# A change to a kernel

A Trainium2 kernel in raw Bass. Each change is traced through the code before it is run; then its result is given, and at the end why.

## The inputs

From the reference program:

~~~python
kernel_name = 'mk_prb_d1_jaxref_r4_fb2474'
_drawn_inputs = setup_inputs
def setup_inputs(seed: int=0):
    np.random.seed(seed)
    _w = jnp.asarray
    def _L0_attn_setup():
        import jax, jax.numpy as jnp
        import numpy as np
        B, S, E = (2, 512, 256)
        H, D = (16, 64)
        def _attention(q, k, v):
            dtype = q.dtype
            logits = jnp.einsum('bqhd,bkhd->bhqk', q.astype(jnp.float32), k.astype(jnp.float32))
            logits = logits / jnp.sqrt(jnp.float32(q.shape[-1]))
            mask = jnp.tril(jnp.ones((q.shape[1], q.shape[1]), dtype=jnp.bool_))
            neg = jnp.asarray(-0.7 * jnp.finfo(logits.dtype).max, dtype=logits.dtype)
            logits = jnp.where(mask, logits, neg)
            probs = jax.nn.softmax(logits, axis=-1).astype(dtype)
            return jnp.einsum('bhqk,bkhd->bqhd', probs, v)
        key = jax.random.key(seed)
        k1, k2, k3 = jax.random.split(key, 3)
        x = jax.random.normal(k1, (B, S, E), dtype=jnp.float32)
        w_qkv = jax.random.normal(k2, (E, H, 3 * D), dtype=jnp.float32) * 0.01
        w_out = jax.random.normal(k3, (H, D, E), dtype=jnp.float32) * 0.01
        return {'x': x, 'w_qkv': w_qkv, 'w_out': w_out}
    _L0_attn_in = _L0_attn_setup()
    def _L0_ffn_setup():
        import jax, jax.numpy as jnp
        import numpy as np
        E = 8
        K = 2
        CAP_FACTOR = 1.0
        key = jax.random.key(seed)
        k0, k1, k2, k3 = jax.random.split(key, 4)
        B, S, M, H = (4, 512, 256, 1024)
        x = jax.random.normal(k0, (B, S, M), jnp.float32)
        wg = jax.random.normal(k1, (M, E), jnp.float32) * 0.02
        w1 = jax.random.normal(k2, (E, M, H), jnp.float32) * 0.02
        b1 = jnp.zeros((E, H), jnp.float32)
        w2 = jax.random.normal(k3, (E, H, M), jnp.float32) * 0.02
        b2 = jnp.zeros((E, M), jnp.float32)
        return {'x': x, 'wg': wg, 'w1': w1, 'b1': b1, 'w2': w2, 'b2': b2}
    _L0_ffn_in = _L0_ffn_setup()
    _d = {'L0_attn_x': _L0_attn_in['x'], 'L0_attn_w_qkv': _L0_attn_in['w_qkv'], 'L0_attn_w_out': _L0_attn_in['w_out'], 'L0_ffn_wg': _L0_ffn_in['wg'], 'L0_ffn_w1': _L0_ffn_in['w1'], 'L0_ffn_b1': _L0_ffn_in['b1'], 'L0_ffn_w2': _L0_ffn_in['w2'], 'L0_ffn_b2': _L0_ffn_in['b2']}
    _x0 = _d['L0_attn_x']
    _d['L0_attn_x'] = jax.random.normal(jax.random.fold_in(jax.random.key(seed), 1), (8, 1024, 256), dtype=_x0.dtype)
    del _x0
    return _d
def setup_inputs(seed=0):
    import zlib
    import numpy as np
    out = dict(_drawn_inputs(seed))
    spreads = {'L0_ffn_b1': (0.0, 0.308), 'L0_ffn_b2': (0.0, 0.1)}
    factors = {'L0_attn_w_qkv': 8.0, 'L0_attn_w_out': 8.0}
    for name, (base, spread) in spreads.items():
        noise = np.random.default_rng([zlib.crc32(name.encode()), seed]).standard_normal(out[name].shape)
        drawn = base * np.exp(spread * noise) if base else spread * noise
        out[name] = jnp.asarray(drawn.astype(out[name].dtype))
    for name, factor in factors.items():
        out[name] = (out[name] * factor).astype(out[name].dtype)
    return out
~~~

## The kernel

This version passes the check below. Parts that the changes do not touch are left out, as marked.

~~~python
from contextlib import ExitStack
import numpy as np
import concourse.bass as bass
from concourse import mybir
F32, F32R, BF16 = mybir.dt.float32, mybir.dt.float32r, mybir.dt.bfloat16
U32 = mybir.dt.uint32
ALU, ACT, AX = mybir.AluOpType, mybir.ActivationFunctionType, mybir.AxisListType
P = 128
BATCH, SEQ, MODEL = 8, 1024, 256
TOKENS = BATCH * SEQ
TILES = TOKENS // P
MC = MODEL // P
HEADS, HDIM = 16, 64
PAIRS = HEADS // 2
QT = SEQ // P
# ... lines 16 to 22 left out
class Count:
    def __init__(self, sem, per, start=0):
        self.sem, self.per, self.start = sem, per, start
    def at(self, n, k):
        return n * self.per + (self.start + k)
# ... lines 28 to 47 left out
def layernorm_and_router(nc, k, x, wg, xn_dram, logits):
    UT = 4
    UNITS = TILES // UT
# ... lines 51 to 55 left out
    with ExitStack() as c:
        sb = lambda n, s, d=F32: c.enter_context(nc.sbuf_tensor(n, s, d))
        ps = lambda n, s: c.enter_context(nc.psum_tensor(n, s, F32))
        sem = lambda n: c.enter_context(nc.semaphore(n))
# ... lines 60 to 78 left out
        back, kept = Count(sem("s_gt"), 1), Count(sem("s_gtc"), 1)
# ... lines 80 to 102 left out
        def _(e):
# ... lines 104 to 116 left out
            def invert(n):
                ts = of_pair(n)
                e.wait_ge(rooted.sem, rooted.at(n, 1))
                e.reciprocal(guess[:], root[:, ts]).then_inc(refine.sem, 1)
# ... lines 121 to 123 left out
                e.scalar_tensor_tensor(sq[:], mv[:, ts, 1], EPS, sq[:], ALU.add, ALU.mult).then_inc(refine.sem, 1)
                e.wait_ge(refine.sem, refine.at(n, 3))
                e.tensor_scalar(sq[:], sq[:], -0.5, 1.5, ALU.mult, ALU.add).then_inc(refine.sem, 1)
# ... lines 127 to 145 left out
        def _(e):
# ... lines 147 to 158 left out
            def keep(u):
                e.wait_ge(back.sem, back.at(u, 1))
# ... lines 161 to 174 left out
        def _(e):
# ... lines 176 to 195 left out
            def turn(u):
# ... lines 197 to 199 left out
                e.transpose(pG[u % 2][:].rearrange("p t c -> p (t c)"), lT[u % 2][:], k["ident"][:]).then_inc(back.sem, 1)
# ... lines 201 to 210 left out
def route(nc, k, logits, pick, slot_token, prefetch, biases, round_first):
    E = EXPERTS
    SLOT_TILES = SLOTS // P
    with ExitStack() as c:
        sb = lambda n, s, d=F32: c.enter_context(nc.sbuf_tensor(n, s, d))
        sem = lambda n: c.enter_context(nc.semaphore(n))
# ... lines 217 to 228 left out
        GT = 2
        GROUPS, MARKS, RING = TILES // GT, GT * TOPK, 4
        column = sb("column", [P, MARKS, P])
        slot_low = sb("slot_low", [P, TILES, TOPK])
        slot_high = sb("slot_high", [P, TILES, TOPK])
# ... lines 234 to 236 left out
        pD, pN = (c.enter_context(nc.psum_tensor(n, [P, TOPK, E, TILES], F32)) for n in ("pD", "pN"))
# ... lines 238 to 251 left out
        def _(e):
            small = {"allow_small_or_imprecise_dtypes": True}
            e.iota(ramp[:], [[0, TILES], [-1, E]], base=E, channel_multiplier=0, **small).then_inc(s_iota, 1)
            e.iota(column[:], [[0, MARKS], [1, P]], base=0, channel_multiplier=0, **small)
            e.iota(token[:], [[P, TILES]], base=0, channel_multiplier=1, **small).then_inc(s_iota, 1)
            biases(e)
        @block.vector
        def _(e):
# ... lines 260 to 268 left out
            chain(e.tensor_reduce(tot[:], ex[:], AX.X, ALU.add))
            chain(e.reciprocal(mx[:], tot[:]))
            chain(e.tensor_tensor(score[:], ex[:], wide(mx[:]), ALU.mult))
            e.wait_ge(s_iota, 1)
            for j in range(TOPK):
# ... lines 274 to 278 left out
                if j == 0:
                    e.wait_ge(s_hot, 1)
                    chain(e.scalar_tensor_tensor(score[:], hot[:, j], -4.0, score[:], ALU.mult, ALU.add))
            chain(e.tensor_tensor(tot[:], top[:, 0, :], top[:, 1, :], ALU.add))
            chain(e.reciprocal(mx[:], tot[:]))
# ... lines 284 to 286 left out
            for j in range(TOPK):
                for x in range(E):
                    init = 0.0 if j == 0 else run[:, 0, x, TILES - 1:TILES]
                    ins = e.tensor_tensor_scan(run[:, j, x, :], pN[:, j, x, :], zeros[:], init, ALU.add, ALU.add)
                chain(ins)
            chain(e.tensor_tensor(rank[:], run[:], pD[:], ALU.add))
# ... lines 293 to 295 left out
            chain(e.tensor_reduce(pos[:], rank[:].rearrange("p j e t -> p j t e"), AX.X, ALU.add))
            chain(e.tensor_scalar(val[:], pos[:], float(CAP), None, ALU.is_lt))
            chain(e.tensor_tensor(pos[:], pos[:], val[:], ALU.mult))
            chain(e.scalar_tensor_tensor(col[:], down[:], -float(CAP), pos[:], ALU.mult, ALU.add))
            row = pick[:, :, 0:TOPK].rearrange("p t j -> p j t")
            chain(e.tensor_scalar(row, col[:], float(E * CAP), None, ALU.add))
# ... lines 302 to 306 left out
            chain(e.scalar_tensor_tensor(high[:], high[:], 1.0, val[:], ALU.add, ALU.mult))
            chain(e.tensor_scalar(slot_high[:].rearrange("p t j -> p j t"), high[:], 1.0, None, ALU.subtract))
            def marks(i, first):
                for b in range(RING):
# ... lines 311 to 314 left out
                    for slot, at, done_ in ((slot_high, at_high, high_), (slot_low, at_low, low_)):
                        e.tensor_tensor(at[b][:], column[:], slot[:, bass.ds(g * GT, GT), :].rearrange("p t (j o) -> p (t j) o", o=1).to_broadcast([P, MARKS, P]),
# ... lines 317 to 324 left out
        def _(e):
# ... lines 326 to 329 left out
            def puts(i, first):
                for b in range(RING):
# ... lines 332 to 337 left out
                    for t in range(GT):
                        ms = slice(t * TOPK, (t + 1) * TOPK)
                        ins = e.activation(put[b][:, ms, :], at_high[b][:, ms, :], ACT.Copy,
                                           scale=token[:, bass.ds(g * GT + t, 1)])
# ... lines 342 to 346 left out
        def _(e):
# ... lines 348 to 354 left out
            def add(i, first, last):
# ... lines 356 to 363 left out
            add(0, True, False)
            with e.Fori(1, GROUPS // RING - 1) as i:
                add(i, False, False)
            add(GROUPS // RING - 1, False, True)
def weight_loads(nc, ctx, w1, b1, w2):
    sb = lambda n, s, d=F32: ctx.enter_context(nc.sbuf_tensor(n, s, d))
    t = {"w1r": sb("w1r", [P, MC, HIDDEN]), "w2r": sb("w2r", [P, HC, MODEL]), "b1r": sb("b1r", [EXPERTS * HC, P]),
         "w1h0": sb("w1h0", [P, MC, HIDDEN], F32R), "w2h0": sb("w2h0", [P, HC, MODEL], F32R),
         "rows": ctx.enter_context(nc.sbuf_tensor("rows", [P, 1], U32)),
         **{n: ctx.enter_context(nc.semaphore(n)) for n in ("s_wload", "s_b1", "s_whi", "s_rows")}}
# ... lines 374 to 381 left out
    def biases(e):
        e.iota(t["rows"][:], [[0, 1]], base=0, channel_multiplier=1).then_inc(t["s_rows"], 1)
        e.wait_ge(t["s_rows"], 1)
        e.indirect_dma_start(t["b1r"][:], None, b1.rearrange("e (h p) -> (e h) p", p=P),
                             bass.IndirectOffsetOnAxis(ap=t["rows"][0:EXPERTS * HC, 0:1], axis=0)).then_inc(t["s_b1"], 16)
    return t, first, biases, round_first
class Start:
    TILES = QT + 1
    def __init__(self, nc, ctx, w_qkv, xn_dram):
        sb = lambda n, s, d=F32: ctx.enter_context(nc.sbuf_tensor(n, s, d))
        sem = lambda n: ctx.enter_context(nc.semaphore(n))
# ... lines 393 to 398 left out
        self.pr = [sb(f"pr{i}", [P, SEQ]) for i in range(-(-self.TILES // self.per))]
# ... lines 400 to 406 left out
        self.s_w, self.s_whi, self.s_wlo, self.s_late = (sem(f"s_start_{n}") for n in ("w", "whi", "wlo", "late"))
        self.s_xn = [sem(f"s_start_xn{i}") for i in range(len(self.pr))]
        self.s_yst = [sem(f"s_yst{i}") for i in range(4)]
    def load(self, e):
# ... lines 411 to 413 left out
        for i, room in enumerate(self.pr):
            n = min(self.per, self.TILES - self.per * i)
# ... lines 416 to 435 left out
def experts(nc, k, xn_dram, slot_token, raw, w1, w2, b2, y_dram, start_of_next):
# ... lines 437 to 439 left out
    GT = GS // P
    with ExitStack() as c:
        sb = lambda n, s, d=F32: c.enter_context(nc.sbuf_tensor(n, s, d))
        ps = lambda n, s: c.enter_context(nc.psum_tensor(n, s, F32))
        sem = lambda n: c.enter_context(nc.semaphore(n))
# ... lines 445 to 466 left out
        wlo = Count(sem("s_wlo"), 2)
# ... lines 468 to 491 left out
        def _(e):
            def load_w(x, q):
                e.dma_start(w1r[:], row(w1v, x).rearrange("e p c h -> (e p) c h")).then_inc(wload.sem, 16)
                e.dma_start(w2r[:], row(w2v, x).rearrange("e p c h -> (e p) c h")).then_inc(wload.sem, 16)
                e.dma_start(b2c[q][:], row(b2, x).to_broadcast([P, MODEL])).then_inc(wload.sem, 16)
            e.dma_start(b2c[0][:], b2[0:1].to_broadcast([P, MODEL])).then_inc(wload.sem, 16)
            def body(i, first, last):
                for par in range(2):
                    x = 2 * i + par
                    for g in range(PER):
                        sg, q = PER * x + g, g % 2
                        if g == 0 and not (last and par == 1):
                            e.wait_ge(wlo.sem, wlo.at(x, 2))
# ... lines 505 to 514 left out
                            load_w(x + 1, 1 - par)
                        if last and par == 1 and g == 1:
                            start_of_next.load(e)
                        for t in range(GT):
                            if first and par == 0 and g == 0:
                                continue
# ... lines 521 to 563 left out
        def _(e):
            def rows(sg, half, q, first=False):
# ... lines 566 to 573 left out
            def up(sg, par, q, hc, first):
# ... lines 575 to 579 left out
                ws = slice(hc * P, (hc + 1) * P)
# ... lines 581 to 587 left out
            def down(sg, par, q, t, first):
# ... lines 589 to 592 left out
                ts_ = slice(t * P, (t + 1) * P)
# ... lines 594 to 600 left out
            rows(0, 0, 0, True)
            e.wait_ge(s_b1c0, 1)
            def body(i, first, last):
                for par in range(2):
                    x = 2 * i + par
                    for g in range(PER):
                        sg = PER * x + g
                        start = first and par == 0 and g == 0
                        for hc in range(HC):
                            if g == 0 and hc == 0:
                                e.wait_ge(wlo.sem, wlo.at(x, 1))
                            up(sg, par, g % 2, hc, start)
                            if hc == 2 and not (last and par == 1 and g == PER - 1):
                                rows(sg + 1, i * PER + (par * PER + g + 1) // 2, (g + 1) % 2)
                            if g == 1 and hc == 1:
                                e.wait_ge(wlo.sem, wlo.at(x, 2))
# ... lines 617 to 623 left out
        def _(e):
            def rows(sg, q, first=False):
# ... lines 626 to 633 left out
            rows(0, 0, True)
            def body(i, first, last):
                for par in range(2):
# ... lines 637 to 640 left out
                    for g in range(PER):
                        sg, q = PER * x + g, g % 2
                        start = first and par == 0 and g == 0
                        for hc in range(HC):
# ... lines 645 to 652 left out
                            if hc == 2 and not (last and par == 1 and g == PER - 1):
                                rows(sg + 1, (g + 1) % 2, start)
            loop(e, body)
        @block.vector
        def _(e):
            def rows(sg, q):
# ... lines 659 to 662 left out
            def split(x, q, j):
                raw, hi, lo = ((w1r, w1h[q], w1l[q]), (w2r, w2h[q], w2l[q]))[j]
                e.wait_ge(whi.sem, whi.at(x, j + 1))
                e.tensor_tensor(lo[:], raw[:], hi[:].bitcast(F32), ALU.subtract).then_inc(wlo.sem, 1)
            def down(sg, par, t, first):
# ... lines 668 to 672 left out
                e.tensor_tensor(yb[t][:], pY[t % 2][:], b2c[par][:], ALU.add).then_inc(yv.sem, 1)
            split(0, 0, 0)
            split(0, 0, 1)
            rows(0, 0)
            def body(i, first, last):
                for par in range(2):
                    x = 2 * i + par
                    for g in range(PER):
                        sg, q = PER * x + g, g % 2
                        start = first and par == 0 and g == 0
                        for hc in range(HC):
# ... lines 684 to 686 left out
                            if hc == 2 and not (last and par == 1 and g == PER - 1):
                                rows(sg + 1, (g + 1) % 2)
# ... lines 689 to 695 left out
def attention_and_sum(nc, k, x, xn_dram, w_qkv, w_out, pick, y_dram, out, start):
    UNITS = BATCH * PAIRS
    HALF = 512
    HT = HALF // P
    GQ = 2 * P
    GROUPS = SEQ // GQ
    AHEAD = Start.TILES
    VW = 4 * HDIM
    BL = 32
    QUARTERS = P // BL
    ROUNDS = [(3, 2), (4, 1), (5, 0), (6,), (7,)]
# ... lines 707 to 712 stand in the diff
    OFFSET = {3: 0, 2: HALF, 4: 0, 1: HALF + 2 * P, 5: 0, 0: HALF + 2 * P, 6: 0, 7: 0}
    width = lambda i: (i + 1) * P
    multiplied_width = {0: 2 * P, 4: 6 * P}
    room = lambda n, i: (len(ROUNDS) * n + ROUND_OF[i]) % RING
    column = lambda n, i, h: 4 * room(n, i) + 2 * ROUNDS[ROUND_OF[i]].index(i) + h
# ... lines 718 to 742 stand in the diff
    def run_at(n, s):
        for j, (later, step) in enumerate(RUN_STEP):
# ... lines 745 to 759 stand in the diff
    class Pieces:
        def __init__(self, sem_, own):
            self.sem, self.value, at = sem_, {}, 0
            for n in range(-1, UNITS + 1):
                for _, p in pieces(n):
                    at += own(p)
                    self.value[n, p] = at
        def at(self, n, name):
            return self.value[n, name]
    with ExitStack() as c:
        sb = lambda n, s, d=F32: c.enter_context(nc.sbuf_tensor(n, s, d))
        ps = lambda n, s: c.enter_context(nc.psum_tensor(n, s, F32))
        sem = lambda n: c.enter_context(nc.semaphore(n))
        two = lambda f: [f(i) for i in range(2)]
        qh, ql = (sb(n, [P, SEQ], F32R) for n in ("qh", "ql"))
        kh, kl = ([two(lambda i: sb(f"{n}f{i}", [P, HALF], F32R)), [sb(f"{n}s", [P, HALF], F32R)] * 2] for n in ("kh", "kl"))
        vv = two(lambda i: sb(f"vv{i}", [P, QT, VW]))
        pT = [sb(f"pT{g}", [P, 2, 2 * g + 2, GQ]) for g in range(GROUPS)]
        sq = {g: sb(f"squares{g}", [P, QUARTERS, 4, 2 * g + 2, BL]) for g in (2, 3)}
        wide = {g: pT[g][:].rearrange("p h k q -> p (h k q)").rearrange("p (a x r) -> p a x r", x=4, a=QUARTERS) for g in (2, 3)}
        pr = start.pr + [sb(f"pr{i}", [P, SEQ]) for i in range(len(start.pr), 2 * RING)]
        negm, rsum, rinv = (sb(n, [P, 4 * RING]) for n in ("negm", "rsum", "rinv"))
        late = start.late
        oh, ol = (sb(f"o{n}", [P, 2 * GQ], F32R) for n in "hl")
        xnh, xnl = (sb(f"xn{n}", [P, 2 * QT, MC, P], F32R) for n in "hl")
# ... lines 785 to 787 left out
        res = sb("res", [P, QT, MODEL])
        yg = two(lambda j: sb(f"yg{j}", [P, MODEL]))
        sel = sb("sel", [P, 4], U32)
        S = two(lambda i: ps(f"S{i}", [P, SEQ]))
        O = ps("O", [P, 2 * GQ])
        banks = [ps(f"W{i}", [P, HALF])[:] for i in range(3)]
        work_bank = lambda name: banks[BANK_OF.get(name, 0)]
# ... lines 795 to 804 left out
        with ExitStack() as pre:
# ... lines 806 to 808 left out
            raw_xn = [pr[t // CT][:, t % CT * MODEL:(t % CT + 1) * MODEL] for t in range(AHEAD)]
# ... lines 810 to 815 left out
            def _(e):
                for t in range(AHEAD):
# ... lines 818 to 824 left out
            def _(e):
                for t in range(AHEAD):
# ... lines 827 to 829 left out
            def _(e):
                for t in range(AHEAD):
                    e.wait_ge(s_hi, t + 1)
                    e.tensor_tensor(flat(xnl[:, t]), bank[t % 4][:, 0:MODEL], flat(xnh[:, t]).bitcast(F32),
                                    ALU.subtract).then_inc(s_lo, 1)
            @block.gpsimd
            def _(e):
# ... lines 837 to 846 stand in the diff
        act = Pieces(sem("s_act"), by_act)
        dve = Pieces(sem("s_dve"), by_dve)
        wload, wvload = Count(sem("s_wload_a"), 32), Count(sem("s_wvload"), 32)
        wscaled = Count(sem("s_wscaled"), 1)
        whi, wlo = (Count(sem(f"s_{n}_a"), MC) for n in ("whi", "wlo"))
# ... lines 852 to 857 left out
        summed = Count(sem("s_summed"), 1)
        block = c.enter_context(nc.Block())
        back = lambda n, s, d: (n, s - d) if s >= d else (n - 1, s - d + STEPS)
# ... lines 861 to 866 stand in the diff
        @block.sync
        def _(e):
            def load_w(m):
                for c_ in range(MC):
                    e.dma_start(wr[:, 2 * c_:2 * c_ + 2], wv[m % PAIRS][:, c_, :, 0:2 * HDIM]).then_inc(wload.sem, 16)
            def load_wv(m):
                for c_ in range(MC):
                    e.dma_start(wvr[:, c_], wvv[m % (PAIRS // 2)][:, c_, :, 2 * HDIM:]).then_inc(wvload.sem, 16)
            def place(n, g):
# ... lines 876 to 882 stand in the diff
                e.wait_ge(dve.sem, dve.at((b + 1) * PAIRS, f"o{g}"))
                e.dma_start(outv[:, b, 2 * g:2 * g + 2], res[:, 2 * g:2 * g + 2]).then_inc(stored[g].sem, 16)
            def refill(b, g):
                if b > 0:
                    e.wait_ge(stored[g].sem, stored[g].at(b - 1, 16))
                e.dma_start(res[:, 2 * g:2 * g + 2], xv[:, b, 2 * g:2 * g + 2]).then_inc(rload[g].sem, 16)
            load_w(1)
            load_wv(1)
            for n in range(UNITS):
                b, u = n // PAIRS, n % PAIRS
                if n + AHEAD < TILES:
                    if n > 0:
                        e.wait_ge(filled.sem, filled.at(n - 1, "xn"))
                    e.dma_start(xnt[:], xnv[n + AHEAD]).then_inc(xload.sem, 16)
                if n == 0:
# ... lines 898 to 916 stand in the diff
                    e.wait_ge(wvlo.sem, wvlo.at(n // 2, MC))
                    load_wv(n // 2 + 2)
                if b > 0 and u == 0:
                    store(b - 1, 3)
                    refill(b, 3)
            for g in range(GROUPS):
                store(BATCH - 1, g)
            for g in range(GROUPS):
                e.wait_ge(stored[g].sem, stored[g].at(BATCH - 1, 16))
        @block.tensor
# ... lines 927 to 935 stand in the diff
                    for ws, xs in ((wh, xnh), (wh, xnl), (wl, xnh)):
                        ins = e.matmul(W, ws[:, 2 * m + of_k], xs[:, t0:t0 + HT, m, :],
                                       start=(i == 0), stop=(i == 3 * MC - 1))
                        i += 1
                return ins
            def values_of(n, name):
# ... lines 942 to 945 left out
                t0 = (2 * pair // PAIRS) % 2 * QT + 2 * i
                for t in range(2):
                    terms = [(xs, ws, m) for m in range(MC) for xs, ws in ((xnh, wvh), (xnh, wvl), (xnl, wvh))]
                    for j, (xs, ws, m) in enumerate(terms):
                        ins = e.matmul(W[:, t * VW:(t + 1) * VW], xs[:, t0 + t, m, :], ws[:, m, :],
                                       start=(j == 0), stop=(j == len(terms) - 1))
                return ins
            def turn_xn(n):
                W = work_bank("xn")
# ... lines 955 to 958 left out
            def out_project(n, name):
                W, g, of = work_bank(name), int(name[1]), n - 1
                if of == 0 and g == 0:
                    e.wait_ge(s_wolo, 1)
                e.wait_ge(olo.sem, olo.at(of, RUN_OF[g] + 1))
                for t in range(2):
                    ts_ = slice(g % 2 * GQ + t * P, g % 2 * GQ + (t + 1) * P)
                    for i, (os_, ws) in enumerate(((oh, woh), (oh, wol), (ol, woh))):
                        ins = e.matmul(W[:, t * MODEL:(t + 1) * MODEL], os_[:, ts_], ws[:, of % PAIRS, :],
                                       start=(i == 0), stop=(i == 2))
                return ins
# ... lines 970 to 976 stand in the diff
                        ins = e.transpose(W[:, at * P:(at + 1) * P], room_of(unit, i, h)[:, cols], k["ident"][:])
                        at += 1
                return ins
            def work(n, name):
                same = [(m, p) for m in (n - 1, n) if m >= -1 for _, p in pieces(m) if BANK_OF.get(p, 0) == BANK_OF[name]]
                same = same[:same.index((n, name))]
                if same:
                    m, p = same[-1]
                    if by_act(p):
                        e.wait_ge(act.sem, act.at(m, p))
                    if by_dve(p):
                        e.wait_ge(dve.sem, dve.at(m, p))
                if name[0] == "p":
                    ins = project(n, name)
                elif name[0] == "v":
                    ins = values_of(n, name)
                elif name == "xn":
                    ins = turn_xn(n)
                elif name[0] == "t":
                    ins = turn_p(n, name)
                else:
                    ins = out_project(n, name)
# ... lines 999 to 1007 stand in the diff
                for i in ROUNDS[r]:
                    off, w = OFFSET[i], multiplied_width.get(i, width(i))
                    for f in range(-(-w // HALF)):
                        cols = min(HALF, w - f * HALF)
                        for j, (t, u) in enumerate(terms):
                            for h in range(2):
                                hs = slice(h * HDIM, (h + 1) * HDIM)
                                ins = e.matmul(S[h][:, off + f * HALF:off + f * HALF + cols], t[hs, i * P:(i + 1) * P],
                                               u[f][n % 2][hs, 0:cols], start=(j == 0), stop=(j == len(terms) - 1))
                                if (f + 1) * HALF >= w and j == len(terms) - 1:
                                    ins.then_inc(score.sem, 1)
            def values(n, j):
                groups = RUN_GROUPS[j]
# ... lines 1021 to 1027 stand in the diff
                            e.wait_ge(act.sem, act.at(m, name))
                        else:
                            e.wait_ge(dve.sem, dve.at(m, name))
                if j == 0:
                    e.wait_ge(act.sem, act.at(n // 2 * 2 - 1, "v1"))
                    if n > 0:
                        e.wait_ge(olo.sem, olo.at(n - 1, RUNS))
                else:
                    e.wait_ge(act.sem, act.at(n // 2 * 2, "v1"))
                    e.wait_ge(olo.sem, olo.at(n, j))
                for g in groups:
                    KT, o0 = 2 * g + 2, g % 2 * GQ
                    for kt in range(KT):
                        a = P if kt == KT - 1 else 0
                        for h in range(2):
                            hs = slice(h * HDIM, (h + 1) * HDIM)
                            vs = slice(n % 2 * P + h * HDIM, n % 2 * P + (h + 1) * HDIM)
                            turned_p = wide_of(g, h, kt, a // P) if in_squares(n, 2 * g) else pT[g][:, h, kt, a:GQ]
                            ins = e.matmul(O[hs, o0 + a:o0 + GQ], vv[n // 2 % 2][:, kt, vs], turned_p,
                                           start=(kt == 0), stop=(kt == KT - 1))
                ins.then_inc(pv.sem, 1)
            for _, name in pieces(-1):
                work(-1, name)
            for n, s in ALL + END:
                if n < UNITS and s % SUB == 0:
                    scores(n, s // SUB)
                for name in names_at(n, s):
                    work(n, name)
                if run_at(n, s):
                    values(*run_at(n, s))
        def keep(e, n, name):
            at = 0
            for i, h, k0, blocks in TURNS[name]:
# ... lines 1061 to 1066 left out
        def _(e):
            def softmax(n, j):
                i, h = ORDER[j]
                c0, p = column(n, i, h), room_of(n, i, h)[:, OFFSET[i]:OFFSET[i] + width(i)]
                e.wait_ge(negmax.sem, negmax.at(n, j + 1))
                e.activation(p, p, ACT.Exp, bias=negm[:, c0:c0 + 1], scale=-1.0, accum_out=rsum[:, c0:c0 + 1]).then_inc(expd.sem, 1)
            def work(n, name):
                W = work_bank(name)
                e.wait_ge(filled.sem, filled.at(n, name))
                if name == "xn":
                    ins = e.activation(xnh[:, (n + AHEAD) % (2 * QT)].rearrange("p m c -> p (m c)"), W[:, 0:MODEL], ACT.Copy)
                elif name[0] == "v":
                    i, pair = int(name[1]) + 2 * ((n + 1) % 2), (n + 1) // 2
                    if pair >= 2:
                        e.wait_ge(pv.sem, pv.at(2 * pair - 3, RUNS))
                    ins = e.activation(flat(vv[pair % 2][:, 2 * i:2 * i + 2, :]), W, ACT.Copy)
                elif name[0] == "t":
                    unit, g = min(n, UNITS - 1), TURNS[name][0][0] // 2
                    if unit > 0:
                        e.wait_ge(pv.sem, pv.at(unit - 1, RUN_OF[g] + 1))
# ... lines 1087 to 1093 stand in the diff
                e.wait_ge(pv.sem, pv.at(n, j + 1))
                if j == 0 and n > 0:
                    e.wait_ge(filled.sem, filled.at(n, "o3"))
                if j > 0:
                    e.wait_ge(filled.sem, filled.at(n + 1, f"o{j - 1}"))
                cols = slice(0, 2 * GQ) if j == 0 else slice((j - 1) * GQ, j * GQ)
                e.activation(oh[:, cols], O[:, cols], ACT.Copy).then_inc(ohi.sem, 1)
            for _, name in pieces(-1):
                work(-1, name)
# ... lines 1103 to 1111 stand in the diff
        @block.vector
        def _(e):
            def row_min(n, j):
                i, h = ORDER[j]
                r, off, w, c0 = ROUND_OF[i], OFFSET[i], width(i), column(n, i, h)
                if i == ROUNDS[r][0]:
                    m, q = (n, r - RING) if r >= RING else (n - 1, r - RING + len(ROUNDS))
                    if m >= 0:
                        for of in ROUNDS[q]:
                            if in_squares(m, of):
# ... lines 1122 to 1136 stand in the diff
                    e.wait_ge(act.sem, act.at(n, name))
                else:
                    e.wait_ge(filled.sem, filled.at(n, name))
                if name == "xn":
                    slot = (n + AHEAD) % (2 * QT)
                    ins = e.tensor_tensor(xnl[:, slot].rearrange("p m c -> p (m c)"), W[:, 0:MODEL],
                                          xnh[:, slot].rearrange("p m c -> p (m c)").bitcast(F32), ALU.subtract)
                elif name[0] == "o":
                    g, of = int(name[1]), n - 1
                    if of % PAIRS == 0:
                        e.wait_ge(rload[g].sem, rload[g].at(of // PAIRS, 16))
                    if of % QT // 2 == g:
                        e.wait_ge(summed.sem, summed.at(of, 1))
                    r = flat(res[:, 2 * g:2 * g + 2, :])
                    ins = e.tensor_tensor(r, W, r, ALU.add)
                elif name[0] == "t":
                    e.wait_ge(pv.sem, pv.at(UNITS - 2, RUN_OF[TURNS[name][0][0] // 2] + 1))
# ... lines 1154 to 1160 stand in the diff
            def square(n, i, h):
# ... lines 1162 to 1169 stand in the diff
            def run(n, j):
                cols = slice(0, 2 * GQ) if j == 0 else slice((j - 1) * GQ, j * GQ)
                e.wait_ge(ohi.sem, ohi.at(n, j + 1))
                e.tensor_tensor(ol[:, cols], O[:, cols], oh[:, cols].bitcast(F32), ALU.subtract).then_inc(olo.sem, 1)
            for _, name in pieces(-1):
                if by_dve(name):
# ... lines 1176 to 1209 stand in the diff
                for c_ in range(MC):
                    e.tensor_tensor(wl_[c_], wr_[c_], wh_[c_].bitcast(F32), ALU.subtract).then_inc(wlo.sem, 1)
            def split_wv(m):
                e.wait_ge(wvload.sem, wvload.at(m, 32))
                e.wait_ge(filled.sem, filled.at(2 * m, "v1"))
                for c_ in range(MC):
                    e.tensor_scalar(wvh[:, c_], flat(wvr[:, c_]), 1.0, 1.0, ALU.mult, ALU.mult).then_inc(wvhi.sem, 1)
# ... lines 1217 to 1229 stand in the diff
                e.tensor_copy(sel[:], pick[:, m, :]).then_inc(picked.sem, 1)
            def fetch(m, j):
                e.wait_ge(picked.sem, picked.at(m, 1))
                if m == 0 and j == 0:
# ... lines 1234 to 1237 left out
            def weigh(m):
# ... lines 1239 to 1242 left out
            def add(m):
                e.wait_ge(sum1.sem, sum1.at(m, 1))
                e.tensor_tensor(yg[0][:], yg[0][:], yg[1][:], ALU.add).then_inc(sum2.sem, 1)
            def total(m):
                e.wait_ge(sum2.sem, sum2.at(m, 1))
                g = m % QT // 2
                if m % QT == 0:
                    e.wait_ge(rload[g].sem, rload[g].at(m // QT, 16))
                else:
                    e.wait_ge(dve.sem, dve.at(m, f"o{g}"))
                r = res[:, m % QT, :]
# ... lines 1254 to 1268 stand in the diff
                    elif name == "split_w" and n + 1 < UNITS:
# ... lines 1270 to 1287 stand in the diff
    with ExitStack() as c:
        k = constants(nc, c)
        pick = c.enter_context(nc.sbuf_tensor("pick", [P, TILES, 4], U32))
        start = Start(nc, c, w_qkv, xn_dram)
        with ExitStack() as c1:
            slot_token = c1.enter_context(nc.sbuf_tensor("slot_token", [P, SLOTS // P], U32))
            raw, first_weights, biases, round_first = weight_loads(nc, c1, w1, b1, w2)
            with ExitStack() as c2:
                logits = c2.enter_context(nc.sbuf_tensor("logits", [P, TILES, EXPERTS], F32))
# ... lines 1297 to 1314 left out
~~~

## The check

Each version is built for the chip and then run in the instruction-level simulator with its race detector on. The run must end, and the outputs must be finite and agree with the reference within bounds. A version can fail by a data race, a semaphore race, a deadlock, NaN or inf, wrong values, a read of memory that it has not written, or a refusal by the build. The simulator fills memory that was never written with NaN and refuses most reads of bytes that still belong to an earlier tile. The race detector takes semaphore waits and drains, with what follows from them, as order. Queue order serves between TensorE's matmuls and transposes, except in the row-tile case below; on another engine it does not order a compute instruction's write after an earlier compute instruction's read, whatever the distance. It also counts as data races, when nothing orders them, two engines on one PSUM bank and 32-partition quadrant, reads included; two matmuls from different row tiles of one tiling mode into one bank and quadrant; and two Pool instructions in which different Q7 cores both read or both write the same 16 partitions, the cores being counted from each operand's start partition. A wait on an engine's compute instruction covers its earlier compute instructions. Most reads of SBUF or PSUM bytes last written under another tensor's name are refused, padding included.

## Change 1, to the kernel above

~~~diff
--- before.py
+++ after.py
@@ -707,6 +707,7 @@
     SUB, RING = 4, 3
     STEPS = SUB * len(ROUNDS)
     ORDER = [(i, h) for rows in ROUNDS for i in rows for h in range(2)]
+    SCALE_ORDER = [(i, h) for rows in ROUNDS for i in (rows if 0 not in rows else rows[::-1]) for h in range(2)]
     PLACE = {row: j for j, row in enumerate(ORDER)}
     FIRST = [sum(2 * len(rows) for rows in ROUNDS[:r]) for r in range(len(ROUNDS) + 1)]
     ROUND_OF = {i: r for r, rows in enumerate(ROUNDS) for i in rows}
@@ -718,25 +719,28 @@
     SQUARED = [4, 5, 6, 7]
     in_squares = lambda n, i: i in SQUARED and n < UNITS - 1
     TURNS = {"t30": [(3, 0, 0, 4)], "t31": [(3, 1, 0, 4)], "t20": [(2, 0, 0, 3)], "t21": [(2, 1, 0, 3)],
-             "t10": [(1, 0, 0, 2), (0, 0, 0, 1)], "t11": [(1, 1, 0, 2), (0, 1, 0, 1)]}
+             "t1": [(1, 0, 0, 2), (1, 1, 0, 2)], "t0": [(0, 0, 0, 1), (0, 1, 0, 1)]}
     TURNS |= {f"t{i}{h}{c}": [(i, h, c * HT, min(HT, i + 1 - c * HT))] for i in SQUARED for c in range(-(-(i + 1) // HT)) for h in range(2)}
-    STEP_OF = {"p2": 0, "p3": 1, "o0": 2,
-               "o1": 4, "v0": 5,
-               "t30": 8, "t31": 8, "o2": 9, "t20": 10, "t21": 10,
-               "v1": 12, "p0": 13, "t10": 14, "t11": 14,
-               "p1": 16, "o3": 17, "xn": 18}
-    BANK_OF = {"p2": 0, "p3": 1, "o0": 2,
-               "o1": 0, "v0": 1,
-               "t30": 2, "t31": 0, "o2": 1, "t20": 2, "t21": 0,
-               "v1": 1, "p0": 2, "t10": 0, "t11": 1,
-               "p1": 0, "o3": 2, "xn": 1}
+    STEP_OF = {"v0": 0, "xn": 1,
+               "t30": 4, "t31": 4, "o0": 5,
+               "t20": 8, "t21": 8, "o1": 9, "v1": 9, "p1": 10, "o2": 11,
+               "p0": 12, "t1": 13,
+               "t0": 16, "p2": 16, "p3": 17, "o3": 18}
+    ACT_STEP = {"v0": 2, "xn": 2, "t30": 4, "t31": 4, "t20": 8, "t21": 8, "v1": 10, "p1": 12,
+                "p0": 12, "t1": 13, "t0": 16, "p2": 17, "p3": 18}
+    DVE_STEP = {"xn": 3, "o0": 6, "o1": 10, "p1": 12, "o2": 12, "p0": 15, "p2": 19, "p3": 19, "o3": STEPS + 2}
+    BANK_OF = {"v0": 0, "xn": 1,
+               "t30": 2, "t31": 0, "o0": 1,
+               "t20": 2, "t21": 0, "o1": 1, "v1": 2, "p1": 0, "o2": 1,
+               "p0": 2, "t1": 0,
+               "t0": 2, "p2": 0, "p3": 1, "o3": 2}
     END_STEP = {4: (UNITS - 1, 12), 5: (UNITS - 1, 16), 6: (UNITS, 0), 7: (UNITS, 4)}
     END_TURNS = {at: [t for t in TURNS if int(t[1]) == i and len(t) == 4] for i, at in END_STEP.items()}
     BANK_OF |= {t: j % 3 for turns in END_TURNS.values() for j, t in enumerate(turns)}
-    BEFORE = ["p0", "p1", "v0", "v1"]
+    BEFORE = ["p0", "p1", "p2", "p3", "v0", "v1"]
     by_act = lambda name: name[0] in "pvx" or (name[0] == "t" and not (len(name) == 4 and name[2] == "1"))
     by_dve = lambda name: name[0] in "pox" or not by_act(name)
-    RUN_STEP = [(0, 19), (1, 7), (1, 15)]
+    RUN_STEP = [(1, 3), (1, 7), (1, 15)]
     RUN_GROUPS = [(0, 1), (2,), (3,)]
     RUN_OF = {g: j for j, groups in enumerate(RUN_GROUPS) for g in groups}
     RUNS = len(RUN_GROUPS)
@@ -745,15 +749,13 @@
             if s == step and 0 <= n - later < UNITS:
                 return n - later, j
         return None
-    POOL_AT = {"choose": 1, "place3_0": 4, "place3_1": 5, "split_w": 6, "fetch0": 8, "fetch1": 9, "weigh": 11, "add": 12,
-               "split_wv": 14, "place2_0": 16, "place2_1": 17, "total": 19}
+    POOL_AT = {"split_w": 1, "total": 5, "choose": 6, "fetch0": 8, "fetch1": 9, "weigh": 13, "add": 14, "split_wv": 17}
     turns_of = lambda i: [t for t in TURNS if i in [at[0] for at in TURNS[t]]]
     turn_unit = lambda n, t: n if t in STEP_OF else END_STEP[TURNS[t][0][0]][0]
     def pieces(n):
         if n < 0:
             return [(0, p) for p in BEFORE]
-        there = {"p0": n + 1 < UNITS, "p1": n + 1 < UNITS, "p2": n < UNITS, "p3": n < UNITS, "v0": n + 1 < UNITS,
-                 "v1": n + 1 < UNITS, "xn": n + AHEAD < TILES}
+        there = {p: n + 1 < UNITS for p in ("p0", "p1", "p2", "p3", "v0", "v1")} | {"xn": n + AHEAD < TILES}
         own = [(s, p) for p, s in STEP_OF.items() if there.get(p, n > 0 if p[0] == "o" else n < UNITS)]
         own += [(s, t) for (m, s), turns in END_TURNS.items() if m == n for t in turns]
         return sorted(own, key=lambda at: at[0])
@@ -837,10 +839,9 @@
                 for g in (2, 3):
                     e.memset(sq[g][:, :, 0::2, 2 * g + 1, :], 0.0)
         score, negmax, expd, scaled = (Count(sem(f"s_{n}"), len(ORDER)) for n in ("score", "negmax", "expd", "scaled"))
-        recip = Count(sem("s_recip"), QT)
+        recip = Count(sem("s_recip"), len(ROUNDS))
         squared = Count(sem("s_squared"), 2 * len(SQUARED))
-        placed = {g: Count(sem(f"s_placed{g}"), 16 * QUARTERS * (QUARTERS - 1)) for g in (2, 3)}
-        pool_placed = {g: Count(sem(f"s_pool_placed{g}"), 16 * QUARTERS) for g in (2, 3)}
+        placed = {g: Count(sem(f"s_placed{g}"), 16 * QUARTERS * QUARTERS) for g in (2, 3)}
         pv = Count(sem("s_pv"), RUNS)
         ohi, olo = Count(sem("s_ohi"), RUNS), Count(sem("s_olo"), RUNS)
         filled = Pieces(sem("s_filled"), lambda name: True)
@@ -861,6 +862,8 @@
         ALL = [(n, s) for n in range(UNITS) for s in range(STEPS)]
         END = [(UNITS, s) for s in range(STEPS)]
         names_at = lambda n, s: [p for at, p in pieces(n) if at == s] if n >= 0 else []
+        def read_at(n, s, step):
+            return [(m, p) for m in (n - 1, n) if m >= 0 for at, p in pieces(m) if step.get(p, at + 1) == s + (n - m) * STEPS]
         def strip(g, a, b):
             to, of = slice(b * BL, (b + 1) * BL), slice(a * BL, (a + 1) * BL)
             return wide[g][to, a].rearrange("p x r -> p (x r)"), sq[g][of, b].rearrange("p x k i -> p (x k i)")
@@ -876,7 +879,7 @@
                 e.wait_ge(squared.sem, squared.at(n, 4 * g - 4))
                 if n > 0:
                     e.wait_ge(pv.sem, pv.at(n - 1, RUN_OF[g] + 1))
-                for a in range(QUARTERS - 1):
+                for a in range(QUARTERS):
                     for b in range(QUARTERS):
                         e.dma_start(*strip(g, a, b)).then_inc(placed[g].sem, 16)
             def store(b, g):
@@ -898,19 +901,16 @@
                     e.wait_ge(s_wolo, 1)
                     for g in range(GROUPS):
                         refill(0, g)
+                if n + 2 < UNITS:
+                    e.wait_ge(wlo.sem, wlo.at(n, MC))
+                    load_w(n + 2)
                 if n > 0:
                     place(n - 1, 3)
                 if b > 0 and u == 0:
-                    store(b - 1, 0)
-                    store(b - 1, 1)
-                    refill(b, 0)
-                    refill(b, 1)
-                if n + 2 < UNITS:
-                    e.wait_ge(wlo.sem, wlo.at(n, MC))
-                    load_w(n + 2)
-                if b > 0 and u == 0:
-                    store(b - 1, 2)
-                    refill(b, 2)
+                    for g in range(3):
+                        store(b - 1, g)
+                    for g in range(3):
+                        refill(b, g)
                 if n < UNITS - 1:
                     place(n, 2)
                 if n % 2 == 0 and n // 2 + 2 < UNITS // 2:
@@ -927,9 +927,9 @@
         def _(e):
             def project(n, name):
                 W, f, of_k = work_bank(name), int(name[1]) // 2, int(name[1]) % 2
-                unit = n + (f == 0)
+                unit = n + 1
                 t0 = unit // PAIRS % 2 * QT + f * HT
-                if name == "p0" and n >= 0:
+                if name == "p1" and n >= 0:
                     e.wait_ge(wlo.sem, wlo.at(n, MC))
                 i = 0
                 for m in range(MC):
@@ -970,7 +970,7 @@
             def turn_p(n, name):
                 W, unit, at = work_bank(name), min(n, UNITS - 1), 0
                 i, h, _, _ = TURNS[name][-1]
-                e.wait_ge(scaled.sem, scaled.at(unit, PLACE[i, h] + 1))
+                e.wait_ge(scaled.sem, scaled.at(unit, SCALE_ORDER.index((i, h)) + 1))
                 for i, h, k0, blocks in TURNS[name]:
                     for b in range(blocks):
                         cols = slice(OFFSET[i] + (k0 + b) * P, OFFSET[i] + (k0 + b + 1) * P)
@@ -999,9 +999,11 @@
                 ins.then_inc(filled.sem, 1)
             def scores(n, r):
                 if r == 0:
-                    e.wait_ge(dve.sem, dve.at(n - 1, "p1"))
+                    e.wait_ge(dve.sem, dve.at(n - 1, "p0"))
+                    if n == 0:
+                        e.wait_ge(dve.sem, dve.at(n - 1, "p1"))
                 if r == 1:
-                    e.wait_ge(dve.sem, dve.at(n, "p3"))
+                    e.wait_ge(dve.sem, dve.at(n - 1, "p3"))
                 if (n, r) > (0, 0):
                     e.wait_ge(negmax.sem, negmax.at(n, FIRST[r]))
                 terms = [(qh, kh), (qh, kl), (ql, kh)]
@@ -1021,7 +1023,6 @@
                 if in_squares(n, 2 * groups[0]):
                     g = groups[0]
                     e.wait_ge(placed[g].sem, placed[g].at(n + 1, 0))
-                    e.wait_ge(pool_placed[g].sem, pool_placed[g].at(n + 1, 0))
                 else:
                     for m, name in [(turn_unit(n, t), t) for g in groups for i in (2 * g, 2 * g + 1) for t in turns_of(i)]:
                         if by_act(name):
@@ -1087,7 +1088,7 @@
                     ins = keep(e, n, name)
                 else:
                     f, of_k = int(name[1]) // 2, int(name[1]) % 2
-                    unit = n + (f == 0)
+                    unit = n + 1
                     ins = e.activation(kh[f][unit % 2][:] if of_k else qh[:, f * HALF:(f + 1) * HALF], W, ACT.Copy)
                 ins.then_inc(act.sem, 1)
             def run(n, j):
@@ -1103,9 +1104,9 @@
             for n, s in ALL + END:
                 if run_at(*back(n, s, 1)):
                     run(*run_at(*back(n, s, 1)))
-                for name in names_at(*back(n, s, 1)):
+                for m, name in read_at(n, s, ACT_STEP):
                     if by_act(name):
-                        work(back(n, s, 1)[0], name)
+                        work(m, name)
                 r, x = s // SUB, s % SUB
                 if n < UNITS and FIRST[r] + x < FIRST[r + 1]:
                     softmax(n, FIRST[r] + x)
@@ -1122,15 +1123,15 @@
                                 e.wait_ge(squared.sem, squared.at(m, 2 * SQUARED.index(of) + h + 1))
                             else:
                                 for t in turns_of(of):
-                                    if TURNS[t][0][1] == h:
+                                    if h in [at[1] for at in TURNS[t]]:
                                         e.wait_ge(filled.sem, filled.at(turn_unit(m, t), t))
                 e.wait_ge(score.sem, score.at(n, FIRST[r + 1] - 1 + h))
                 e.tensor_tensor_reduce(room_of(n, i, h)[:, off:off + w], S[h][:, off:off + w], late[:, SEQ - w:], 1.0, -MASKED,
                                        ALU.add, ALU.min, negm[:, c0:c0 + 1]).then_inc(negmax.sem, 1)
-            def reciprocals(n, i):
-                c0 = column(n, i, 0)
-                e.wait_ge(expd.sem, expd.at(n, PLACE[i, 1] + 1))
-                e.reciprocal(rinv[:, c0:c0 + 2], rsum[:, c0:c0 + 2]).then_inc(recip.sem, 1)
+            def reciprocals(n, r):
+                c0, c1 = column(n, ROUNDS[r][0], 0), column(n, ROUNDS[r][-1], 1) + 1
+                e.wait_ge(expd.sem, expd.at(n, FIRST[r + 1]))
+                e.reciprocal(rinv[:, c0:c1], rsum[:, c0:c1]).then_inc(recip.sem, 1)
             def work(n, name):
                 W = work_bank(name)
                 if by_act(name):
@@ -1154,7 +1155,7 @@
                     ins = keep(e, n, name)
                 else:
                     f, of_k = int(name[1]) // 2, int(name[1]) % 2
-                    unit, cols = n + (f == 0), slice(f * HALF, (f + 1) * HALF)
+                    unit, cols = n + 1, slice(f * HALF, (f + 1) * HALF)
                     hi, lo = (kh[f][unit % 2][:], kl[f][unit % 2][:]) if of_k else (qh[:, cols], ql[:, cols])
                     ins = e.tensor_tensor(lo, W, hi.bitcast(F32), ALU.subtract)
                 ins.then_inc(dve.sem, 1)
@@ -1162,8 +1163,7 @@
                 g, KT = i // 2, i + 1
                 if n > 0 and i % 2 == 0 and h == 0:
                     e.wait_ge(placed[g].sem, placed[g].at(n, 0))
-                    e.wait_ge(pool_placed[g].sem, pool_placed[g].at(n, 0))
-                e.wait_ge(scaled.sem, scaled.at(n, PLACE[i, h] + 1))
+                e.wait_ge(scaled.sem, scaled.at(n, SCALE_ORDER.index((i, h)) + 1))
                 e.transpose(sq[g][:, :, 2 * h + i % 2, 0:KT, :],
                             room_of(n, i, h)[:, OFFSET[i]:OFFSET[i] + KT * P].rearrange("p (k b i) -> p b k i", b=QUARTERS, i=BL)
                             ).then_inc(squared.sem, 1)
@@ -1176,34 +1176,35 @@
                     work(-1, name)
             for n, s in ALL + END:
                 r, x = s // SUB, s % SUB
+                m, q = back(n, s, SUB)[0], (r - 1) % len(ROUNDS)
+                if x == 0 and 0 <= m < UNITS:
+                    reciprocals(m, q)
                 if run_at(*back(n, s, 1)):
                     run(*run_at(*back(n, s, 1)))
+                for of, name in read_at(n, s, DVE_STEP):
+                    if by_dve(name):
+                        work(of, name)
                 if n < UNITS and x < len(ROUNDS[r]):
                     for h in range(2):
                         row_min(n, FIRST[r] + 2 * x + h)
                 if (n, s) == (0, 2):
                     e.wait_ge(s_wohi, 1)
                     e.tensor_tensor(wol[:], wo_raw, woh[:].bitcast(F32), ALU.subtract).then_inc(s_wolo, 1)
-                if n < UNITS and 2 <= x < 2 + len(ROUNDS[r]):
-                    reciprocals(n, ROUNDS[r][x - 2])
-                for name in names_at(*back(n, s, 1)):
-                    if by_dve(name):
-                        work(back(n, s, 1)[0], name)
-                m, q = back(n, s, SUB)[0], (r - 1) % len(ROUNDS)
-                if x >= 2 and 0 <= m < UNITS and in_squares(m, ROUNDS[q][0]):
-                    square(m, ROUNDS[q][0], x - 2)
+                if x == 2 and 0 <= m < UNITS and in_squares(m, ROUNDS[q][0]):
+                    for h in range(2):
+                        square(m, ROUNDS[q][0], h)
         @block.gpsimd
         def _(e):
             def scale(n, j):
-                i, h = ORDER[j]
+                i, h = SCALE_ORDER[j]
                 c0, p = column(n, i, h), room_of(n, i, h)[:, OFFSET[i]:OFFSET[i] + width(i)]
-                e.wait_ge(recip.sem, recip.at(n, j // 2 + 1))
+                e.wait_ge(recip.sem, recip.at(n, ROUND_OF[i] + 1))
                 e.tensor_scalar(p, p, rinv[:, c0:c0 + 1], 1.0, ALU.mult, ALU.mult).then_inc(scaled.sem, 1)
             def split_w(m):
                 e.wait_ge(wload.sem, wload.at(m, 32))
                 e.tensor_scalar(raw_q, raw_q, -QSCALE, 1.0, ALU.mult, ALU.mult).then_inc(wscaled.sem, 1)
                 e.wait_ge(wscaled.sem, wscaled.at(m, 1))
-                e.wait_ge(filled.sem, filled.at(m, "p3"))
+                e.wait_ge(filled.sem, filled.at(m - 1, "p3"))
                 for c_ in range(MC):
                     e.tensor_scalar(wh_[c_], wr_[c_], 1.0, 1.0, ALU.mult, ALU.mult).then_inc(whi.sem, 1)
                 e.wait_ge(whi.sem, whi.at(m, MC))
@@ -1217,13 +1218,6 @@
                 e.wait_ge(wvhi.sem, wvhi.at(m, MC))
                 for c_ in range(MC):
                     e.tensor_tensor(wvl[:, c_], flat(wvr[:, c_]), wvh[:, c_].bitcast(F32), ALU.subtract).then_inc(wvlo.sem, 1)
-            def place_rest(n, g, b):
-                if b == 0:
-                    e.wait_ge(squared.sem, squared.at(n, 4 * g - 4))
-                    if n > 0:
-                        e.wait_ge(pv.sem, pv.at(n - 1, RUN_OF[g] + 1))
-                for i in (b, b + 1):
-                    e.dma_start(*strip(g, QUARTERS - 1, i)).then_inc(pool_placed[g].sem, 16)
             def choose(m):
                 if m > 0:
                     e.wait_ge(summed.sem, summed.at(m - 1, 1))
@@ -1254,15 +1248,18 @@
                 e.tensor_tensor(r, r, yg[0][:], ALU.add).then_inc(summed.sem, 1)
             e.wait_ge(s_wo, 16)
             e.tensor_scalar(woh[:], wo_raw, 1.0, 1.0, ALU.mult, ALU.mult).then_inc(s_wohi, 1)
-            for n, s in ALL:
+            for n, s in ALL + END:
                 r, x = s // SUB, s % SUB
                 m, q = back(n, s, SUB)[0], (r - 1) % len(ROUNDS)
-                if x >= 2:
-                    scale(n, FIRST[r] + x - 2)
-                elif m >= 0 and len(ROUNDS[q]) > 1:
-                    scale(m, FIRST[q] + 2 + x)
+                if x == 0 and 0 <= m < UNITS:
+                    for j in range(FIRST[q], FIRST[q + 1]):
+                        scale(m, j)
                 for name, at in POOL_AT.items():
                     if s != at:
+                        continue
+                    if name == "total" and n > 0:
+                        total(n - 1)
+                    if n == UNITS:
                         continue
                     if name == "choose":
                         choose(n)
@@ -1270,18 +1267,12 @@
                         split_w(n)
                     elif name == "split_wv" and n % 2 == 0 and n // 2 + 1 < UNITS // 2:
                         split_wv(n // 2)
-                    elif name[:6] == "place3" and n > 0:
-                        place_rest(n - 1, 3, 2 * int(name[7]))
-                    elif name[:6] == "place2" and n < UNITS - 1:
-                        place_rest(n, 2, 2 * int(name[7]))
                     elif name[:5] == "fetch":
                         fetch(n, int(name[5]))
                     elif name == "weigh":
                         weigh(n)
                     elif name == "add":
                         add(n)
-                    elif name == "total":
-                        total(n)
 def program(nc, x, w_qkv, w_out, wg, w1, b1, w2, b2, out):
     xn_dram = nc.dram_tensor("xn", (TOKENS, MODEL), F32).ap()
     y_dram = nc.dram_tensor("y", (SLOTS, MODEL), F32).ap()
~~~

### Trace

1. The hunks, in order.
 - `SCALE_ORDER` is added.
 - The turns are regrouped as `t1`/`t0`. `STEP_OF` and `BANK_OF` are rewritten, and `ACT_STEP`/`DVE_STEP` are new. `BEFORE` gains p2 and p3, and values run 0 moves to (1,3).
 - `POOL_AT` and `pieces` change.
 - `recip` becomes 5 per unit and `placed` 256. `pool_placed` goes. `read_at` is added.
 - Sync: 16 placement DMAs, with loads and stores reordered.
 - Tensor: projections serve unit n+1, and the `scores` waits and the `turn_p` index change.
 - ACT: the loop uses `read_at`.
 - DVE: reciprocals go per round, readers are reordered, squares are both at x=2.
 - Pool: scales are batched at x=0, the loop extends over END, and `total(n-1)` runs at step 5.

2. Scale order. Only round (5,0) is reversed, giving (0,0),(0,1),(5,0),(5,1). `turn_p` and `square` both use `SCALE_ORDER.index(...) + 1`, and Pool increments in that order. `t0` ends with (0,1), so its wait covers both heads. Closed.

3. Reciprocals. Round 0 spans columns 4·room to 4·room+4, and a one-row round spans two columns. `expd.at(n, FIRST[r + 1])` covers each written `rsum`. One increment per round makes 5, matching `recip.at(n, ROUND_OF[i] + 1)`. Reuse three rounds later passes a `row_min`, which waits for turns or squares that themselves waited for `scaled`. Closed.

4. Projection operands. p0 overwrites the first half of `qh` after tensor step 12; its last score use is row 0 at step 8. p2 and p3 follow row 7's scores at step 16, and their `filled` wait covers those matmuls, since the Trainium skill's TensorE page says matmuls complete in program order. `scores(n,0)` needs only the first halves; in a steady unit p1 precedes p0 in `dve`, while for n=0 the order is p0, p1 and the extra p1 wait closes it. `split_w(n)` waits for `filled.at(n - 1, "p3")`, and p1 waits for `wlo`. Closed.

5. Placements. 4·4 DMAs of 16 give 256, equal to 16·4·4. Both `values` and the next `square` wait for the whole amount. The removed Pool wait goes with the removed Pool DMAs. Closed.

6. Does the late o3 block sync at a batch change? At n=8, `store(0,3)` waits for o3 of 8, which DVE reads at (9,2). Sync loads unit 9's xn only afterwards, so tensor may stop at (9,1). DVE before (9,2) needs only scores issued at (9,0), and DVE's xn is at 3. Thus o3 completes and sync moves on. For `total(n-1)`, Pool at (n,5) comes before DVE's earliest o0 at (n,6), and o3 of n-1 is at (n,2). No cycle in these trips.

7. Does the reader order equal the counting order? In a middle unit DVE reads xn 3, o0 6, o1 10, p1 and o2 12, p0 15, p2 and p3 19, o3 22; `Pieces` counts the same sequence. ACT's order also matches. Now the tail, UNITS = 64. `DVE_STEP["o3"]` = 22 puts o3 of 63 at (64,2). END turns have no entry, so they use `at + 1`: row 6's turns, belonging to pieces(64) at step 0, are read at (64,1).
 `by_dve` takes `t610` and `t611`. Let V be `dve.at(63, "o3")`. `Pieces` gives t610 V+1 and t611 V+2, but DVE really increments t610 to V, t611 to V+1, o3 to V+2. A wait for V is met by t610.

8. Who relies on V? Row 6's turns are t600, t610, t601, t611, in banks 0, 1, 2, 0. For t601 the last piece in bank 2 is o3 of 63, so tensor waits only for `dve` ≥ V, met by t610's increment. It then overwrites bank 2, where the unread o3 product lies. DVE reads t611 next, whose `filled` comes after t601's, so DVE's o3 always reads `W` after the overwrite.
 Is that late read ordered with ACT's read of t601, also in bank 2? ACT waits for `filled` of t601. DVE's t611 waits for tensor, and tensor's t611 in bank 0 waits for ACT's t600, not t601. The o3 branch then waits for `filled`; its `summed` wait (of=62, 62%8//2 = 3) concerns Pool's total(62). `square` is off for unit 63. Nothing orders ACT's t601 read against DVE's o3 read in the same bank and quadrants. The Trainium skill's PSUM page counts read against read of two engines as a collision.

9. Another user of V is Pool's `total(63)` at (64,5). Its g is 7//2 = 3, so it executes `e.wait_ge(dve.sem, dve.at(m, f"o{g}"))` with V, then `e.tensor_tensor(r, r, yg[0][:], ALU.add)` on `res[:, 7]`. DVE's o3 of 63 reads and writes `res[:, 6:8]` and raises the count only to V+2. Pool's other wait is `sum2`, on its own side, and o3's `summed` wait is for total(62). Two read-modify-writes of the same SBUF bytes are unordered. This is a data race even if the timing happens to separate them.

10. Does the next turn in bank 2 race too? Row 7's t700 in bank 0 follows t611 and waits for V+2, which o3 supplies. Tensor's t701 comes later on that queue, so it stands after DVE's o3 read. Closed.

11. o3 of unit 64: tensor issues it at (64,18), and `there.get(p, n > 0 ...)` includes it. DVE would read it where s + (n−64)·20 = 22, that is at (65,2). END holds only n=64 with s from 0 to 19, so it is never read. Sync's final `store(7,3)` waits for `dve.at(64, "o3")`, the last count, which stays one short. This hangs for certain once the run gets that far.

12. Ranking. The main loop closed where tested. The first fault met is near (64,1) to (64,5): the reordered DVE count lets tensor overwrite bank 2, leaves ACT and DVE unordered on that bank, and leaves Pool and DVE unordered on `res`. The overwrite also spoils values, but those are judged only after the end. The missing last o3 hangs the final store later. With the race detector on, the data race should be reported before that hang; a deadlock report is the main alternative.

Verdict before the run: it fails with a data race (chance of passing: 2 in 100).

### Result

The version failed with a data race.

~~~text
PsumBankConflict: PSUM bank conflict (core 0): DVE READ(W2) and the earlier Activation READ(W2) both use PSUM bank 7, partitions 0-31, and nothing orders them: the earlier instruction is Activation instruction #2903 and engine DVE is only synchronized with Activation instructions through #2902.
Prior Instruction I-34033 : ACT Activation wait:S[s_pv]>=189 out=[dt.float32@pT3_set+1024:[[4096, 128], [256, 3], [1, 128]]] in=[dt.float32@W2_set:[[512, 128], [1, 384]], 0, 1, 0] func=ActivationFunctionType.Copy  update:S[s_act]++1
Current Instruction I-40507 : DVE TensorTensor wait:S[s_summed]>=63 out=[dt.float32@res_set+1536:[[2048, 128], [1, 512]]] in=[dt.float32@W2_set:[[512, 128], [1, 512]], dt.float32@res_set+1536:[[2048, 128], [1, 512]]] op=AluOpType.add  update:S[s_dve]++1
  Fi
~~~

## Trying a fix

Steps 7 and 8 of the trace found this: DVE I-40507, waiting for `s_summed` 63, is the late `o3` of unit 63 on W2; Activation I-34033, a 384-column copy into pT3, reads `t601`. Step 11's unread last `o3` shares the cause. The repair tried here reads both before any later piece is counted.

~~~diff
--- before.py
+++ after.py
@@ -864,5 +864,6 @@
         names_at = lambda n, s: [p for at, p in pieces(n) if at == s] if n >= 0 else []
         def read_at(n, s, step):
-            return [(m, p) for m in (n - 1, n) if m >= 0 for at, p in pieces(m) if step.get(p, at + 1) == s + (n - m) * STEPS]
+            return [(m, p) for m in (n - 1, n) if m >= 0 for at, p in pieces(m)
+                    if (at + 1 if p == "o3" and m >= UNITS - 1 else step.get(p, at + 1)) == s + (n - m) * STEPS]
         def strip(g, a, b):
             to, of = slice(b * BL, (b + 1) * BL), slice(a * BL, (a + 1) * BL)
~~~

DVE now reads `o3` of unit 63 at (63,19), before `t610`, so its count matches `Pieces`; tensor's `t601` and Pool's `total(63)` then wait for the real read. The last `o3` is read at (64,19), inside `END`, and frees the final store. Tensor reaches (63,18) on work that precedes DVE's new wait, so a deadlock looks unlikely. The main risk is a second tail fault that this one hid. Chance of passing: 88 in 100.

The patched version passed the check.

The run confirms that the simulated kernel ends with values in bounds and no reported race; the patched version was not run on a chip. The patch cures the fault: the counts again name the real `o3` reads, and the last `o3` falls inside `END`. It gives up only the late `o3` read of pieces(63) and pieces(64), now at step 19 of their own unit. Earlier units keep the change's schedule.

## Why change 1 failed

The deciding rule is that a wait for a piece's number in `Pieces` covers that piece only if no piece numbered after it can be counted before it; otherwise something else must order its read. Before the change every reader ran one step behind tensor, so `o3` was read before row 6's turns, and the last `o3` inside `END`.

The second fault, by the code, has its own rule: a counted piece must also be reached by its reader's loop, or the count stays short and a wait for its last number never ends.

The rule on two engines reading one bank is in the check and on the PSUM page of the Trainium skill. A chip is harmed too: the `o3` product is overwritten, and reads that overlap in time collide.

The trace in hindsight. The verdict before the run was right. Steps 7 and 8 decided it, and they hold: the swapped count, then the pair of reads in bank 2 that was reported.
Two other findings were not reported by the failing run. By the code, Pool's `total(63)` could pass beside `o3`'s update of `res[:, 6:8]`; the order in the patched version closes that. The `o3` of pieces(64) was due at (65,2), outside `END`; the patched version reads it at (64,19). Neither the `res` race nor the hang was shown by a run of its own.

To carry over. When a change gives some pieces their own reader steps while a shared counter is still numbered in producer order, list the consumer's order through the drained tail, including pieces that take the default step, and check that the loop reaches the last delayed one.
